# A change to a kernel

A Trainium2 kernel in raw Bass. Each change is traced through the code before it is run; then its result is given, and at the end why.

## The inputs

From the reference program:

~~~python
kernel_name = 'mk_decoder_preln_d1_seqx_r8_a9c4f9'
~~~

The reference program's inputs, by name, type and shape:

~~~text
x: float32 [32, 100, 256]
ctx_512: float32 [32, 1444, 64]
L0_attn_Wq: float32 [256, 256]
L0_attn_bq: float32 [256]
L0_attn_Wk: float32 [256, 256]
L0_attn_bk: float32 [256]
L0_attn_Wv: float32 [256, 256]
L0_attn_bv: float32 [256]
L0_attn_Wg: float32 [256, 256]
L0_attn_bg: float32 [256]
L0_attn_Wo: float32 [256, 256]
L0_attn_bo: float32 [256]
L0_attn_gn_w: float32 [256]
L0_attn_gn_b: float32 [256]
L0_attn_decay: float32 [16]
L0_xattn_Wq: float32 [2048, 256]
L0_xattn_w_kc_q: float32 [16, 128, 192]
L0_xattn_w_kc_kv: float32 [16, 128, 64]
L0_xattn_W_qr: float32 [16, 192, 64]
L0_xattn_W_kr: float32 [16, 64, 64]
L0_xattn_Wo: float32 [256, 2048]
L0_ffn_w1: float32 [704, 256]
L0_ffn_w2: float32 [704, 256]
L0_ffn_w3: float32 [256, 704]
~~~

## The kernel

This version passes the check below. Parts that the changes do not touch are left out, as marked.

~~~python
from contextlib import ExitStack
import numpy as np
import concourse.bass as bass
from concourse import mybir
F32 = mybir.dt.float32
F32R = mybir.dt.float32r
ALU = mybir.AluOpType
ACT = mybir.ActivationFunctionType
AX = mybir.AxisListType
B, S, E = 32, 100, 256
H, HD = 16, 16
L, DC = 1444, 64
K, DQ, R = 128, 192, 64
F = 704
P = 128
# ... lines 16 to 22 left out
        self.sem = ctx.enter_context(nc.semaphore(name))
# ... lines 24 to 51 left out
        for parity in (1, 0):
# ... lines 53 to 59 left out
        for parity in (1, 0):
# ... lines 61 to 64 left out
def phase_retention(nc, d, ahead):
    with ExitStack() as ctx:
        def sb(name, shape, dt=F32):
            return ctx.enter_context(nc.sbuf_tensor("a_" + name, shape, dt))
        def ps(name, shape):
            return ctx.enter_context(nc.psum_tensor("a_" + name, shape, F32))
# ... lines 71 to 123 left out
        ring = ps("ring", [P, 2, 512])
# ... lines 125 to 259 left out
        def _(act):
# ... lines 261 to 265 left out
            def copy_xnT(k):
                act.wait_ge(unit.sem, unit.at(k - 1, 10))
                for c in range(EC):
                    act.wait_ge(unit.sem, unit.at(k, c + 1))
                    act.copy(xh[:, c], ring[:, c, 0:GT]).then_inc(act_read.sem, 1)
            def copy_qk(k, w):
# ... lines 272 to 275 left out
                for c, (dst, u) in enumerate(((qT, 2), (qT, 3)) if w == 0 else ((kT, 4), (kT, 5))):
                    act.wait_ge(unit.sem, unit.at(k, u + 1))
                    act.activation(dst[:, c], ring[:, c, 0:GT], ACT.Identity,
# ... lines 279 to 284 left out
            def copy_attn(k, b):
                act.wait_ge(av_filled.sem, av_filled.at(k, b + 1))
                act.wait_ge(av_turned.sem, av_turned.at(k, b))
                act.copy(av[:], pav[:, 0:GT]).then_inc(av_copied.sem, 1)
            def copy_y(k):
                act.wait_ge(o_filled.sem, o_filled.at(k, 0))
                for c in range(EC):
                    act.wait_ge(y_turned.sem, y_turned.at(k, c + 1))
                    act.copy(yT[:, c], po[:, c, 0:GT]).then_inc(yT_copied.sem, 1)
# ... lines 294 to 321 left out
        def _(dve):
# ... lines 323 to 341 left out
            def split_low(k):
                dve.wait_ge(unit.sem, unit.at(k - 1, 10))
                for c in range(EC):
                    dve.wait_ge(act_read.sem, act_read.at(k, c + 1))
                    dve.tensor_tensor(xl[:, c], ring[:, c, 0:GT], xh[:, c].bitcast(F32),
# ... lines 347 to 351 left out
            def read_vg(k, parity, b):
                u = 6 + b
                dve.wait_ge(unit.sem, unit.at(k, u + 1))
                dve.tensor_tensor(vaug[:, parity, b, :, 0:HD],
                                  ring[0:S, u % 2, 0:E].rearrange("p (h e) -> p h e", h=H),
                                  bvg[:, 0:E].rearrange("p (h e) -> p h e", h=H),
                                  ALU.add).then_inc(dve_read.sem, 1)
                dve.tensor_tensor(z[:, parity, b], ring[0:S, u % 2, E:2 * E], bvg[:, E:2 * E],
# ... lines 360 to 482 left out
        def _(pe):
# ... lines 484 to 493 left out
            def turn_xn(k):
                for c in range(EC):
                    ring_free(k, c)
                    pe.wait_ge(xn_ready.sem, xn_ready.at(k, GB))
                    for b in range(GB):
                        mm = pe.transpose(ring[:, c, b * S:(b + 1) * S], xn[:, b, c * P:(c + 1) * P],
# ... lines 500 to 503 left out
            def project_qk(k, w):
                if w == 0:
                    pe.wait_ge(x_low.sem, x_low.at(k, EC))
                for c in range(EC):
# ... lines 508 to 510 left out
                    for n, (ww, xx, kc) in enumerate(parts):
                        mm = pe.matmul(ring[:, u % 2, 0:GT], ww[:, w, kc, c * P:(c + 1) * P], xx[:, kc],
                                       start=n == 0, stop=n == len(parts) - 1)
                    mm.then_inc(unit.sem, 1)
            def project_vg(k, b):
# ... lines 516 to 518 left out
                for n, (ww, xx, kc) in enumerate(parts):
                    mm = pe.matmul(ring[0:S, u % 2, :], xx[:, kc, b * S:(b + 1) * S], ww[:, kc],
# ... lines 521 to 599 left out
def replicate(a, rows):
    return np.ascontiguousarray(np.broadcast_to(a, (rows,) + a.shape))
# ... lines 602 to 628 left out
def phase_query_weights(nc, d, ahead, t):
    with ExitStack() as ctx:
        def sb(name, shape, dt=F32):
            return ctx.enter_context(nc.sbuf_tensor("w_" + name, shape, dt))
        def sem(name):
            return ctx.enter_context(nc.semaphore("w_" + name))
        wq, wkcq = ahead.wq, ahead.wkcq
        wqr = sb("wqr", [2 * R, HP, 3, P])
        wkr = sb("wkr", [2 * R, HP, 2 * DC])
        bank = ctx.enter_context(nc.psum_tensor("w_bank", [P, 8, 512], F32))
# ... lines 639 to 667 left out
        def _(act):
            for n in range(N_WC):
                h, c = n // EC, n % EC
                act.wait_ge(filled, n + 1)
                act.copy(t["wch"][:, c, h * DQ:(h + 1) * DQ], bank[:, n % 8, 0:DQ]).then_inc(split, 1)
        @block.vector
        def _(dve):
            for n in range(N_WC + HP):
                h, c = n // EC, n % EC
                dve.wait_ge(filled, n + 1)
                if n < N_WC:
                    dve.wait_ge(split, n + 1)
                    cols = slice(h * DQ, (h + 1) * DQ)
# ... lines 681 to 687 left out
def query_weights(ctx, nc):
    return {n: ctx.enter_context(nc.sbuf_tensor("q_" + n, shape, dt)) for n, shape, dt in (
        ("wch", [P, EC, H * DQ], F32R), ("wcl", [P, EC, H * DQ], F32R), ("ac", [P, H, 3, DC], F32),
        ("cosq", [P, 3, S], F32), ("sinq", [P, 3, S], F32))}
def phase_queries(nc, d, t, ahead):
    wch, wcl, ac, cosq, sinq = (t[n] for n in ("wch", "wcl", "ac", "cosq", "sinq"))
    with ExitStack() as ctx:
        def sb(name, shape, dt=F32):
            return ctx.enter_context(nc.sbuf_tensor("q_" + name, shape, dt))
        def ps(name, shape):
            return ctx.enter_context(nc.psum_tensor("q_" + name, shape, F32))
# ... lines 699 to 711 left out
        qs = sb("qs", [DC, 2, GB, 4, S])
# ... lines 713 to 770 left out
        def _(act):
            act.sem_inc(p_copied.sem, p_copied.credit)
            def copy_high(k, parity):
                act.wait_ge(q_filled.sem, q_filled.at(k - 2, MC))
                for c in range(EC):
                    act.wait_ge(xn_turned.sem, xn_turned.at(k, c + 1))
                    act.copy(xh[:, parity, c], pT[:, c, 0:GT]).then_inc(x_high.sem, 1)
            def slot(k, parity, more):
                for p in range(HP):
# ... lines 780 to 783 left out
                    for side in range(2):
                        cp = act.copy(qs[:, buf, :, 2 * (p % 2) + side],
                                      pp[DC * side:DC * side + DC, p % 2, 0:GT].rearrange("e (b s) -> e b s", b=GB))
# ... lines 787 to 792 left out
        def _(dve):
# ... lines 794 to 817 left out
            def table(t, c, rows):
                return t[rows, c].unsqueeze(1).broadcast_to([rows.stop - rows.start, GB, S])
            def rotate(k, p):
                full, top, bottom = slice(0, P), slice(0, DC), slice(DC, P)
# ... lines 822 to 825 left out
                for c, ops in enumerate(steps):
                    m = 3 * p + c
                    dve.wait_ge(q_filled.sem, q_filled.at(k, m + 1))
                    for rows, tab, to, place in ops:
                        mul = dve.tensor_tensor(
                            rot[to, p % 2, place].rearrange("e (b s) -> e b s", b=GB),
                            pq[rows, m % 4, 0:GT].rearrange("e (b s) -> e b s", b=GB), table(tab, c, rows), ALU.mult)
# ... lines 833 to 847 left out
        def _(pe):
# ... lines 849 to 858 left out
            def project(k, parity, m):
                pe.wait_ge(q_rotated.sem, q_rotated.at(k, m - 3))
                cols = slice(m * P, (m + 1) * P)
# ... lines 862 to 866 left out
            def absorb(k, p):
                pe.wait_ge(q_rotated.sem, q_rotated.at(k, 3 * p + 3))
                pe.wait_ge(p_copied.sem, p_copied.at(k, p - 1))
                for j in range(3):
                    for side in range(2):
                        mm = pe.matmul(pp[DC * side:DC * side + DC, p % 2, 0:GT], ac[:, 2 * p + side, j],
# ... lines 873 to 886 left out
def layout_queries(i):
    wqr = i["L0_xattn_W_qr"]
    cols = []
    for h in range(H):
        e = np.arange(P) if h % 2 == 0 else np.arange(DC, DQ)
        rest = np.arange(P, DQ) if h % 2 == 0 else np.arange(DC)
        rows = np.concatenate([e, (e + DQ // 2) % DQ, rest, (rest + DQ // 2) % DQ])
        cols.append(wqr[h][rows].T)
    wqr = np.stack(cols).reshape(2, HP, R, 3, P).transpose(0, 2, 1, 3, 4).reshape(2 * R, HP, 3, P)
    wkr = np.zeros((2, R, HP, 2, DC), np.float32)
# ... lines 897 to 903 left out
    return {
        "xWq": i["L0_xattn_Wq"], "w_kc_q": i["L0_xattn_w_kc_q"],
        "W_qrT": np.ascontiguousarray(wqr), "W_krT": wkr.reshape(2 * R, HP, 2 * DC),
# ... lines 907 to 911 left out
LREST = L - LFULL * LC
QROWS = H * S
MR = -(-QROWS // 13)
MR += MR % 2
MB = -(-QROWS // MR)
HALF = QROWS // 2
BANK = HALF // 2
PR = 4
def rows_of(c):
    return LFULL + (1 if c < LREST else 0)
def start_of(c):
    return c * LFULL + min(c, LREST)
def block_rows(r):
    return min(MR, QROWS - r * MR)
class Ring:
    def __init__(self, ctx, nc, name, units, last_units, last):
        self.index = {u: n for n, u in enumerate(units)}
        self.last_index = {u: n for n, u in enumerate(last_units)}
        self.last = last
        self.each = len(units) // 2
        assert len(units) % 2 == 0
        self.filled = [ctx.enter_context(nc.semaphore(f"{name}_filled{i}")) for i in range(2)]
        self.read = [ctx.enter_context(nc.semaphore(f"{name}_read{i}")) for i in range(2)]
    def place(self, n, unit):
        if isinstance(n, int) and n >= self.last:
            i = self.last_index[(n,) + unit]
            return i % 2, (self.last + 1) * self.each + i // 2 + 1
        i = self.index[unit]
        return i % 2, n * self.each + (self.each + i // 2 + 1)
def weights_for_cross(ctx, nc, d):
    ahead = Ahead(ctx, nc, "x")
    ahead.wkc = ahead.tensor("wkc", [K, H, DC], d["w_kc_kv"].rearrange("h k e -> k h e"))
    ahead.woT = ahead.tensor("woT", [K, H, E], d["xWoT"].rearrange("(h k) e -> k h e", k=K))
    ahead.ident = ahead.tensor("ident", [P, P], d["ident"])
    ahead.cosk = ahead.tensor("cosk", [LP, LC, DC], d["cosk"])
    ahead.sink = ahead.tensor("sink", [LP, LC, DC], d["sink"])
    return ahead
def phase_cross_attention(nc, d, ahead):
    with ExitStack() as ctx:
        def sb(name, shape, dt=F32):
            return ctx.enter_context(nc.sbuf_tensor("x_" + name, shape, dt))
        def ps(name, shape):
            return ctx.enter_context(nc.psum_tensor("x_" + name, shape, F32))
        def sig(name, each, credit=0):
            return Signal(ctx, nc, "x_" + name, each, credit)
        def transfer(name, amount, credit=0):
            return Transfer(ctx, nc, "x_" + name, credit, amount)
        ident, cosk, sink, wkc, woT = ahead.ident, ahead.cosk, ahead.sink, ahead.wkc, ahead.woT
        ones = sb("ones", [P, DC])
        wco = sb("wco", [P, H // 2, E])
        raw = sb("raw", [LP, 2, LC, DC])
        t1 = sb("t1", [LP, LC, DC])
        t2 = sb("t2", [LP, LC, DC])
        rotated = sb("rotated", [LP, LC, DC])
        kv = sb("kv", [LP, 2, LC, DC])
        ks = sb("ks", [LP, LC, 2 * DC])
        ka = sb("ka", [P, 2, L], F32R)
        kb = sb("kb", [P, 2, L], F32R)
        qraw = sb("qraw", [P, QROWS])
        qa = sb("qa", [P, 2, QROWS], F32R)
        qb = sb("qb", [P, 2, QROWS], F32R)
        mx = sb("mx", [MR, MB, 3])
        negm = sb("negm", [MR, MB])
        mrow = sb("mrow", [MB, MR], F32R)
        prob = sb("prob", [LP, PR, QROWS])
        acc = sb("acc", [LP, 2, QROWS])
        ctxs = sb("ctxs", [P, 2, BANK])
        dens = sb("dens", [P, 2, BANK])
        rden = sb("rden", [P, 2, BANK])
        ctxn = sb("ctxn", [P, 2, BANK])
        xr = sb("xr", [S, 2, E])
        x2 = sb("x2", [S, 2, E])
        psc = ps("scores", [P, 2, 2, 512])
        pav = ps("context", [P, 2, 512])
        ring = ps("ring", [P, 2, 512])
        ORDER = [("scores", j) for j in range(4)] + [("context", j) for j in range(2)]
        PIECES = len(ORDER)
        C_M = 10
        side = {(c, i): [] for c in range(LC) for i in range(PIECES)}
        for place, u in (((0, 1), ("kvT", 0)), ((0, 3), ("kvT", 1)), ((1, 1), ("kvT", 2)), ((1, 3), ("out",)),
# ... lines 992 to 999 stand in the diff
        beside = {c: [u for i in range(PIECES) for u in side[c, i]] for c in range(LC)}
        units = [u for c in range(LC) for u in beside[c]]
        ends = [("out",), ("den", 0), ("den", 1)]
        rg = Ring(ctx, nc, "x_ring", units, [(n,) + u for n in (B - 1, B, B + 1) for u in ends], B - 1)
        memset = sig("memset", 0)
        raw_zeroed = sig("raw_zeroed", 0)
        rows_set = sig("constant_rows_set", 0)
        wco_filled = sig("wco_filled", 0)
        wco_copied = sig("wco_copied", 0)
        q_loaded = transfer("q_loaded", 32)
        kv_loaded = transfer("kv_loaded", 32)
        xr_loaded = transfer("xr_loaded", 16, 16)
        m_stored = transfer("m_stored", 16)
        m_loaded = transfer("m_loaded", 16)
        x2_stored = transfer("x2_stored", 16, 32)
        rope_terms = sig("rope_terms", 3, 3)
        kv_roped = sig("kv_roped", 1, 1)
        q_high = sig("q_high", 1, 1)
        q_low = sig("q_low", 1, 1)
        kv_kept = sig("kv_kept", 1, 1)
        kv_high = sig("kv_high", 1, 1)
        kv_low = sig("kv_low", 1, 1)
        max_ready = sig("maxima_ready", 1, 1)
        rden_ready = sig("denominators_inverted", 4, 4)
        ctx_normed = sig("context_normed", 2, 2)
        s_filled = sig("scores_filled", 2 * LC)
        exp_done = sig("exp_done", 2 * LC, 2)
        av_done = sig("context_added", LC, 3)
        acc_done = sig("sums_added", LC - 1, 3)
        ctx_saved = sig("context_saved", 1)
        span = [(start_of(4 * i), start_of(4 * i + 3) + rows_of(4 * i + 3)) for i in range(3)]
        block = ctx.enter_context(nc.Block())
        N_MEMSET = 6
        def in_turn(eng, slot):
            slot(-1, 1, True)
            slot(0, 0, True)
            with eng.Fori(0, (B - 2) // 2) as i:
                for parity in (1, 0):
                    slot(i * 2 + (2 - parity), parity, True)
            slot(B - 1, 1, False)
        def is_at(n, value):
            return isinstance(n, int) and n == value
        @block.sync
        def _(sp):
            def load_kv(n, parity):
                wait(sp, kv_roped.sem, kv_roped.at(n - 3, 1))
                rows = d["ctx"][bass.ds(n, 1)].rearrange("b l e -> (b l) e")
                sp.dma_start(raw[0:LFULL, parity].rearrange("p c e -> p (c e)"),
                             rows[0:LFULL * LC].rearrange("(p c) e -> p (c e)", c=LC)).then_inc(kv_loaded.sems[parity], 16)
                sp.dma_start(raw[LFULL:LP, parity, 0:LREST].rearrange("p c e -> p (c e)"),
                             rows[LFULL * LC:L].rearrange("(p c) e -> p (c e)", c=LREST)
                             ).then_inc(kv_loaded.sems[parity], 16)
            def load_q(n, parity):
                wait(sp, q_low.sem, q_low.at(n - 2, 1))
                for rows in (slice(0, DC), slice(DC, P)):
                    sp.dma_start(qraw[rows], d["qp"][bass.ds(n, 1)].rearrange("b e n -> (b e) n")
                                 ).then_inc(q_loaded.sems[parity], 16)
            def load_xr(n, parity):
                bank, value = rg.place(n, ("out",))
                wait(sp, rg.read[bank], value)
                sp.dma_start(xr[:, parity], d["x1"][bass.ds(n, 1)].rearrange("b s e -> (b s) e")
                             ).then_inc(xr_loaded.sems[parity], 16)
            def store_x2(n, parity):
                bank, value = rg.place(n + 2, ("out",))
                sp.wait_ge(rg.read[bank], value)
                sp.dma_start(d["x2"][bass.ds(n, 1)].rearrange("b s e -> (b s) e"), x2[:, parity]
                             ).then_inc(x2_stored.sems[parity], 16)
            def load_m(n, parity):
                bank, value = rg.place(n - 1, ("mT",))
# ... lines 1069 to 1075 stand in the diff
                if ahead:
                    load_kv(n + 2, parity)
                    load_q(n + 2, parity)
                load_xr(n, parity)
                if store:
                    store_x2(n - 2, parity)
                load_m(n + 1, 1 - parity)
            for parity in range(2):
                sp.sem_inc(x2_stored.sems[parity], x2_stored.credit)
                sp.sem_inc(xr_loaded.sems[parity], xr_loaded.credit)
            load_q(0, 0)
            sp.wait_ge(raw_zeroed.sem, 1)
            load_kv(0, 0)
            load_kv(1, 1)
            load_q(1, 1)
            sp.wait_ge(memset.sem, N_MEMSET)
            sp.wait_ge(rows_set.sem, 3)
            load_m(0, 0)
            slot(0, 0, False)
            slot(1, 1, False)
            with sp.Fori(1, (B - 2) // 2) as i:
                for parity in range(2):
                    slot(i * 2 + parity, parity, True)
            slot(B - 2, 0, True, False)
            load_xr(B - 1, 1)
            store_x2(B - 3, 1)
            store_x2(B - 2, 0)
            store_x2(B - 1, 1)
            for parity in range(2):
                sp.wait_ge(x2_stored.sems[parity], x2_stored.done(B - 2 + parity, parity))
        @block.gpsimd
        def _(pool):
            pool.memset(raw[:], 0.0).then_inc(raw_zeroed.sem, 1)
            for t, v in ((ones[:], 1.0), (ctxn[:], 0.0), (acc[:], 1.0), (ctxs[:], 0.0), (xr[:], 0.0), (mx[:], 0.0)):
                pool.memset(t, v).then_inc(memset.sem, 1)
            pool.sem_inc(acc_done.sem, acc_done.credit)
# ... lines 1112 to 1120 stand in the diff
                bank, value = rg.place(n - 1, ("den", 1))
                pool.wait_ge(rg.filled[bank], value)
                for c in range(1, LC):
                    rows = rows_of(c)
                    pool.wait_ge(exp_done.sem, exp_done.at(n, 2 * c + 2))
                    first = prob[0:rows, 0] if c == 1 else acc[0:rows, parity]
                    if c > 1:
                        pool.wait_ge(acc_done.sem, acc_done.at(n, c - 1))
                    pool.tensor_tensor(acc[0:rows, parity], first, prob[0:rows, c % PR],
                                       ALU.add).then_inc(acc_done.sem, 1)
            in_turn(pool, slot)
        @block.scalar
        def _(act):
            act.sem_inc(exp_done.sem, exp_done.credit)
            def exponentials(n, c, u):
                rows = rows_of(c)
                if u == 0:
                    act.wait_ge(av_done.sem, av_done.at(n, c - 3))
                    act.wait_ge(acc_done.sem, acc_done.at(n, max(c - 4, 1) if c >= PR else c - 3))
                act.wait_ge(s_filled.sem, s_filled.at(n, 2 * c + u + 1))
                act.activation(prob[0:rows, c % PR, u * HALF:(u + 1) * HALF].rearrange("p (j s) -> p j s", j=2),
                               psc[0:rows, u, :, 0:BANK], ACT.Exp).then_inc(exp_done.sem, 1)
            def copy_turned(n, parity, i):
                if i == 0:
                    wait(act, s_filled.sem, s_filled.at(n, 0))
                bank, value = rg.place(n, ("kvT", i))
# ... lines 1147 to 1153 stand in the diff
                act.wait_ge(rg.filled[bank], value)
                act.copy(dens[:, j], ring[:, bank, 0:BANK]).then_inc(rg.read[bank], 1)
            def save_context(n):
                act.wait_ge(av_done.sem, av_done.at(n, 0))
                act.wait_ge(ctx_normed.sem, ctx_normed.at(n - 1, 2))
                act.copy(ctxs[:], pav[:, :, 0:BANK]).then_inc(ctx_saved.sem, 1)
            def slot(n, parity, more):
                if more:
                    act.wait_ge(kv_roped.sem, kv_roped.at(n, 1))
                    bank, value = rg.place(n - 1, ("kvT", 2))
                    wait(act, rg.filled[bank], value)
                    act.copy(ks[:, :, 0:DC].bitcast(F32R), rotated[:]).then_inc(kv_high.sem, 1)
                for c in range(LC):
                    if c == 1 and not is_at(n, -1) and not is_at(n, 0):
                        save_context(n)
                    for u in range(2):
                        if not is_at(n, -1):
                            exponentials(n, c, u)
                        if 2 * c + u in (0, 1, 2) and more:
                            copy_turned(n, 1 - parity, 2 * c + u)
                        if (c, u) in ((5, 0), (6, 0)):
                            save_den(n, c - 5)
                    if c == 1 and more:
                        wait(act, av_done.sem, av_done.at(n, 0))
                        act.copy(kv[:, 1 - parity], rotated[:]).then_inc(kv_kept.sem, 1)
            in_turn(act, slot)
            save_context(B)
            for j in range(2):
                save_den(B, j)
        @block.vector
        def _(dve):
            ahead.wait(dve)
            def rope(n, parity):
                dve.wait_ge(kv_loaded.sems[parity], kv_loaded.done(n + 1, parity))
                half = DC // 2
                dve.tensor_tensor(t1[:], raw[:, parity], cosk[:], ALU.mult).then_inc(rope_terms.sem, 1)
                for to, frm in ((slice(0, half), slice(half, DC)), (slice(half, DC), slice(0, half))):
                    dve.tensor_tensor(t2[:, :, to], raw[:, parity, :, frm], sink[:, :, to],
                                      ALU.mult).then_inc(rope_terms.sem, 1)
                wait(dve, kv_kept.sem, kv_kept.at(n - 1, 1))
                dve.wait_ge(rope_terms.sem, rope_terms.at(n, 3))
                dve.tensor_tensor(rotated[:], t1[:], t2[:], ALU.add).then_inc(kv_roped.sem, 1)
            def split_kv(n):
                dve.wait_ge(kv_high.sem, kv_high.at(n, 1))
                dve.tensor_tensor(ks[:, :, DC:2 * DC].bitcast(F32R), rotated[:], ks[:, :, 0:DC],
                                  ALU.subtract).then_inc(kv_low.sem, 1)
            def split_q(n, parity):
                dve.wait_ge(q_loaded.sems[parity], q_loaded.done(n + 1, parity))
# ... lines 1202 to 1208 stand in the diff
                dve.wait_ge(rg.read[bank], value)
                cols = slice(half * (BANK // 2), (half + 1) * (BANK // 2))
                dve.reciprocal(rden[:, j, cols], dens[:, j, cols]).then_inc(rden_ready.sem, 1)
            def normalise(n, j):
                wait(dve, ctx_saved.sem, ctx_saved.at(n, 0))
                dve.wait_ge(rden_ready.sem, rden_ready.at(n, 2 * j + 2))
                bank, value = rg.place(n, ("out",))
                dve.wait_ge(rg.filled[bank], value)
                dve.tensor_tensor(ctxn[:, j], ctxs[:, j], rden[:, j], ALU.mult).then_inc(ctx_normed.sem, 1)
            def output(n, parity):
                bank, value = rg.place(n, ("out",))
                dve.wait_ge(rg.filled[bank], value)
                wait(dve, xr_loaded.sems[parity], xr_loaded.done(n - 2, parity))
                wait(dve, x2_stored.sems[parity], x2_stored.done(n - 4, parity))
                dve.tensor_tensor(x2[:, parity], ring[0:S, bank, 0:E], xr[:, parity],
                                  ALU.add).then_inc(rg.read[bank], 1)
            def maximum(n, r, i):
                bank, value = rg.place(n, ("max", r, i))
                dve.wait_ge(rg.filled[bank], value)
                a, b = span[i]
                dve.tensor_reduce(mx[0:block_rows(r), r, i:i + 1], ring[0:block_rows(r), bank, 0:b - a], AX.X,
                                  ALU.max).then_inc(rg.read[bank], 1)
            def slot(n, parity, more, ahead):
                for c in range(LC):
                    if c == 0 and more:
                        split_kv(n)
                        split_q(n, 1 - parity)
                    for u in beside[c]:
                        if u[0] == "out":
                            output(n, parity)
                        elif u[0] == "max" and more:
                            maximum(n, u[1], u[2])
                        elif u[0] == "mT" and more:
                            bank, value = rg.place(n, u)
                            dve.wait_ge(rg.filled[bank], value)
                            dve.tensor_copy(mrow[:], ring[0:MB, bank, 0:MR]).then_inc(rg.read[bank], 1)
                    if c in (5, 6, 7, 8):
                        invert(n, (c - 5) // 2, (c - 5) % 2)
                    if c in (6, 8):
                        normalise(n, (c - 6) // 2)
                    if c == C_M - 1 and more:
                        for i in (1, 2):
                            bank, value = rg.place(n, ("max", MB - 1, i))
                            dve.wait_ge(rg.read[bank], value)
                        dve.tensor_reduce(negm[:], mx[:], AX.X, ALU.max, negate=True).then_inc(max_ready.sem, 1)
                    if c == LC - 1 and ahead:
                        rope(n + 1, parity)
            for h in range(H // 2):
                dve.wait_ge(wco_filled.sem, h + 1)
                dve.tensor_copy(wco[:, h], ring[:, h % 2, 0:E]).then_inc(wco_copied.sem, 1)
            dve.wait_ge(memset.sem, N_MEMSET)
            rope(-1, 0)
            slot(-1, 1, True, True)
            slot(0, 0, True, True)
            with dve.Fori(0, (B - 4) // 2) as i:
                for parity in (1, 0):
                    slot(i * 2 + (2 - parity), parity, True, True)
            slot(B - 3, 1, True, True)
            slot(B - 2, 0, True, False)
            slot(B - 1, 1, False, False)
            output(B, 0)
            for j in range(2):
                for half in range(2):
                    invert(B, j, half)
                normalise(B, j)
            output(B + 1, 1)
        @block.tensor
        def _(pe):
            ahead.wait(pe)
            pe.sem_inc(av_done.sem, av_done.credit)
            for h in range(H // 2):
                wait(pe, wco_copied.sem, h - 1)
                for s in range(2):
                    mm = pe.matmul(ring[DC * s:DC * s + DC, h % 2, 0:E], wkc[:, h + s * (H // 2)],
                                   woT[:, h + s * (H // 2)], start=True, stop=True)
                mm.then_inc(wco_filled.sem, 1)
            pe.wait_ge(wco_copied.sem, H // 2)
            pe.wait_ge(memset.sem, N_MEMSET)
            def scores(n, parity, c, u, j):
                rows, a = rows_of(c), start_of(c)
                cols = slice(u * HALF + j * BANK, u * HALF + (j + 1) * BANK)
                out = psc[0:rows, u, j, 0:BANK]
                if j == 0:
                    pe.wait_ge(exp_done.sem, exp_done.at(n, 2 * c + u - 1))
                pe.matmul(out, ka[:, parity, a:a + rows], qa[:, parity, cols], start=True, stop=False)
                if c == 0 and u == 0 and j == 0:
                    pe.wait_ge(m_loaded.sems[parity], m_loaded.done(n, parity))
                mm = pe.matmul(out, kb[:, parity, a:a + rows], qb[:, parity, cols], start=False, stop=True)
                if j == 1:
                    mm.then_inc(s_filled.sem, 1)
            def context(n, parity, c, j):
                rows = rows_of(c)
                if j == 0:
                    pe.wait_ge(exp_done.sem, exp_done.at(n, 2 * c + 2))
                if c == 0 and j == 0:
                    wait(pe, ctx_saved.sem, ctx_saved.at(n, 0))
                for s in range(2):
                    cols = slice(s * HALF + j * BANK, s * HALF + (j + 1) * BANK)
                    mm = pe.matmul(pav[DC * s:DC * s + DC, j, 0:BANK], kv[0:rows, parity, c],
                                   prob[0:rows, c % PR, cols], start=c == 0, stop=c == LC - 1)
                if j == 1:
                    mm.then_inc(av_done.sem, 1)
            def piece(n, parity, c, i):
                kind, which = ORDER[i]
                if kind == "scores":
                    scores(n, parity, c, which // 2, which % 2)
                elif c >= 1:
                    context(n, parity, c - 1, which)
                elif not is_at(n, 0):
                    context(n - 1, 1 - parity, LC - 1, which)
            def make(n, parity, u):
                bank, value = rg.place(n, u)
                wait(pe, rg.read[bank], value - 1)
                if u[0] == "kvT":
                    pe.wait_ge(kv_low.sem, kv_low.at(n, 1))
                    a = span[u[1]][0]
                    for c in range(4 * u[1], 4 * u[1] + 4):
                        rows, b = rows_of(c), start_of(c) - a
                        mm = pe.transpose(ring[:, bank, b:b + rows], ks[0:rows, c], ident[0:rows, 0:rows])
                elif u[0] == "den":
                    wait(pe, acc_done.sem, acc_done.at(n, 0))
                    for s in range(2):
                        cols = slice(s * HALF + u[1] * BANK, s * HALF + (u[1] + 1) * BANK)
                        mm = pe.matmul(ring[DC * s:DC * s + DC, bank, 0:BANK], ones[0:LP], acc[:, 1 - parity, cols],
                                       start=True, stop=True)
                elif u[0] == "out":
                    for h in range(H // 2):
                        if h % 4 == 0:
                            wait(pe, ctx_normed.sem, ctx_normed.at(n - 1, h // 4 + 1))
                        mm = pe.matmul(ring[0:S, bank, 0:E], ctxn[:, h // 4, (h % 4) * S:(h % 4 + 1) * S],
                                       wco[:, h], start=h == 0, stop=h == H // 2 - 1)
                elif u[0] == "max":
                    if u[1] == 0 and u[2] == 0:
# ... lines 1342 to 1349 stand in the diff
                    mm = pe.transpose(ring[0:MB, bank, 0:MR], negm[:], ident[0:MR, 0:MR])
                mm.then_inc(rg.filled[bank], 1)
            def slot(n, parity, more):
                if is_at(n, 0):
                    pe.wait_ge(rows_set.sem, 3)
                for c in range(LC):
                    for i in range(PIECES):
                        if not is_at(n, -1):
                            piece(n, parity, c, i)
                        for u in side[c, i]:
                            if more or u[0] in ("den", "out"):
                                make(n, parity, u)
            in_turn(pe, slot)
            for j in range(2):
                context(B - 1, 1, LC - 1, j)
            for u in ends:
                make(B, 0, u)
            make(B + 1, 1, ("out",))
def layout_cross(i):
    sin, cos = rope_tables(L, DC)
    half = DC // 2
    sin = np.concatenate([-sin[:, :half], sin[:, half:]], 1)
    def by_row(t):
        padded = np.concatenate([t, np.zeros((LP * LC - L, DC), np.float32)])
        out = padded[:LFULL * LC].reshape(LFULL, LC, DC)
        last = np.zeros((1, LC, DC), np.float32)
        last[0, :LREST] = t[LFULL * LC:]
        return np.ascontiguousarray(np.concatenate([out, last])).astype(np.float32)
    return {"ctx": i["ctx_512"], "cosk": by_row(cos), "sink": by_row(sin), "w_kc_kv": i["L0_xattn_w_kc_kv"],
            "xWoT": np.ascontiguousarray(i["L0_xattn_Wo"].T), "ident": np.eye(P, dtype=np.float32)}
FC = 6
FM = -(-F // FC)
FW_EPS = 1e-8
def hidden_rows(m):
    return min(FM, F - m * FM)
def weights_for_ffn(ctx, nc, d):
    ahead = Ahead(ctx, nc, "f")
    ahead.ident = ahead.tensor("ident", [P, P], d["ident"])
    ahead.w1 = ahead.tensor("w1", [P, EC, F], d["w1T"].rearrange("(c p) f -> p c f", p=P))
    ahead.w2 = ahead.tensor("w2", [P, EC, F], d["w2T"].rearrange("(c p) f -> p c f", p=P))
    return ahead
def phase_ffn(nc, d, ahead):
    with ExitStack() as ctx:
        def sb(name, shape, dt=F32):
            return ctx.enter_context(nc.sbuf_tensor("f_" + name, shape, dt))
        def ps(name, shape):
            return ctx.enter_context(nc.psum_tensor("f_" + name, shape, F32))
        def sig(name, each, credit=0):
            return Signal(ctx, nc, "f_" + name, each, credit)
        ident = ahead.ident
        ones = sb("ones", [P, P])
        mhalf = sb("mhalf", [S, GB])
        w = [ahead.w1, ahead.w2, sb("w3", [P, FC, E])]
        below = sb("below", [P, 2, FC * E])
        t12 = sb("t12", [P, 2, EC, F], F32R)
        t3 = sb("t3", [P, FC, E], F32R)
        part = sb("part", [P, 3, 24])
        total = sb("total", [P, 3])
        mean = sb("mean", [P, 3])
        thr = sb("thr", [P, 3])
        nthr = sb("nthr", [P, 3])
        x = sb("x", [S, 2, GB, E])
        stats = sb("stats", [S, GB, 6])
        mv = sb("mv", [S, GB, 2])
        veps = sb("veps", [S, GB])
        rstd = sb("rstd", [S, GB])
        xn = sb("xn", [S, GB, E])
        xh = sb("xh", [P, 2, EC, GT], F32R)
        xl = sb("xl", [P, 2, EC, GT], F32R)
        th = sb("th", [FM, 2, GT])
        hid = sb("hid", [FM, 2, GT])
        hh = sb("hh", [FM, 2, FC, GT], F32R)
        hl = sb("hl", [FM, 2, FC, GT], F32R)
        y = sb("y", [S, 2, GB, E])
        pT = ps("pT", [P, EC, 512])
        ph = ps("ph", [P, 2, 2, 512])
        po = ps("po", [P, 2, 512])
        loaded = sig("weights_loaded", 0)
        constants = sig("constants_set", 0)
        w3_zeroed = sig("w3_zeroed", 0)
# ... lines 1430 to 1502 left out
        def _(act):
            act.sem_inc(h_high.sem, h_high.credit)
            def copy_high(k, parity):
                act.wait_ge(h_filled.sem, h_filled.at(k - 2, FC))
                for c in range(EC):
                    act.wait_ge(xn_turned.sem, xn_turned.at(k, c + 1))
                    act.copy(xh[:, parity, c], pT[:, c, 0:GT]).then_inc(x_high.sem, 1)
            def slot(k, parity, more):
                for m in range(FC):
# ... lines 1512 to 1519 left out
                    act.copy(hh[0:n, parity, m], hid[0:n, m % 2]).then_inc(h_high.sem, 1)
# ... lines 1521 to 1665 left out
def build(nc, d):
    for name, shape in (("x1", (B, S, E)), ("x2", (B, S, E)), ("qp", (B, DC, QROWS)), ("m", (2, MB, MR))):
# ... lines 1668 to 1698 left out
~~~

## The check

Each version is built for the chip and then run in the instruction-level simulator with its race detector on. The run must end, and the outputs must be finite and agree with the reference within bounds. A version can fail by a data race, a semaphore race, a deadlock, NaN or inf, wrong values, a read of memory that it has not written, or a refusal by the build. The simulator fills memory that was never written with NaN and refuses most reads of bytes that still belong to an earlier tile.

## Change 1, to the kernel above

~~~diff
--- before.py
+++ after.py
@@ -992,8 +992,8 @@
                          ((C_M, 2), ("mT",)), ((4, 5), ("den", 0)), ((5, 5), ("den", 1))):
             side[place].append(u)
         maxima = iter([("max", m // 3, m % 3) for m in range(3 * MB)])
-        for c, at_pieces in ((2, (0, 1, 1, 2, 3, 3)), (3, (0, 1, 1, 2, 3, 3)), (4, (0, 1, 1, 2, 3, 3)), (5, (0, 1, 2, 3)),
-                             (6, (0, 1, 2, 3)), (7, (0, 1, 2, 3)), (8, (0, 1, 2, 3)), (9, (0, 1, 1, 2, 3))):
+        for c, at_pieces in ((2, (1, 1, 3, 3, 5, 5)), (3, (1, 1, 3, 3, 5, 5)), (4, (1, 1, 3, 3, 5, 5)), (5, (1, 1, 3, 3)),
+                             (6, (1, 1, 3, 3)), (7, (1, 1, 3, 3)), (8, (1, 1, 3, 3)), (9, (1, 1, 3, 3, 5))):
             for i in at_pieces:
                 side[c, i].append(next(maxima))
         assert next(maxima, None) is None
@@ -1069,7 +1069,7 @@
                 sp.wait_ge(rg.read[bank], value)
                 sp.dma_start(d["m"][parity], mrow[:].bitcast(F32)).then_inc(m_stored.sems[parity], 16)
                 sp.wait_ge(m_stored.sems[parity], m_stored.done(n, parity))
-                sp.dma_start(qb[DC:DC + 1, parity].bitcast(F32),
+                sp.dma_start(qb[0:1, parity].bitcast(F32),
                              d["m"][parity].rearrange("r m -> (r m)")[0:QROWS].unsqueeze(0)
                              ).then_inc(m_loaded.sems[parity], 16)
             def slot(n, parity, store, ahead=True):
@@ -1112,9 +1112,9 @@
             pool.wait_ge(raw_zeroed.sem, 1)
             pool.wait_ge(memset.sem, N_MEMSET)
             for t in (kb, qb):
-                pool.memset(t[DC:P].bitcast(F32), 0.0).then_inc(rows_set.sem, 1)
+                pool.memset(t[0:DC].bitcast(F32), 0.0).then_inc(rows_set.sem, 1)
             pool.wait_ge(rows_set.sem, 2)
-            pool.memset(kb[DC:DC + 1].bitcast(F32), 1.0).then_inc(rows_set.sem, 1)
+            pool.memset(kb[0:1].bitcast(F32), 1.0).then_inc(rows_set.sem, 1)
             def slot(n, parity, more):
                 if is_at(n, -1):
                     return
@@ -1147,7 +1147,7 @@
                 act.wait_ge(rg.filled[bank], value)
                 a, b = span[i]
                 act.copy(ka[:, parity, a:b], ring[:, bank, 0:b - a])
-                act.copy(kb[0:DC, parity, a:b], ring[0:DC, bank, 0:b - a]).then_inc(rg.read[bank], 1)
+                act.copy(kb[DC:P, parity, a:b], ring[0:DC, bank, 0:b - a]).then_inc(rg.read[bank], 1)
             def save_den(n, j):
                 wait(act, ctx_normed.sem, ctx_normed.at(n - 1, j + 1))
                 bank, value = rg.place(n, ("den", j))
@@ -1202,7 +1202,7 @@
                 wait(dve, s_filled.sem, s_filled.at(n, 0))
                 dve.tensor_copy(qa[:, parity], qraw[:]).then_inc(q_high.sem, 1)
                 dve.wait_ge(q_high.sem, q_high.at(n, 1))
-                dve.tensor_tensor(qb[0:DC, parity], qraw[0:DC], qa[0:DC, parity].bitcast(F32),
+                dve.tensor_tensor(qb[DC:P, parity], qraw[DC:P], qa[DC:P, parity].bitcast(F32),
                                   ALU.subtract).then_inc(q_low.sem, 1)
             def invert(n, j, half):
                 bank, value = rg.place(n, ("den", j))
@@ -1342,8 +1342,9 @@
                         pe.wait_ge(q_low.sem, q_low.at(n, 1))
                     a, b = span[u[2]]
                     r = u[1]
+                    rows, keys = ((slice(0, DC), ka), (slice(DC, P), kb))[(3 * r + u[2]) % 2]
                     mm = pe.matmul(ring[0:block_rows(r), bank, 0:b - a],
-                                   qa[:, 1 - parity, r * MR:r * MR + block_rows(r)], ka[:, 1 - parity, a:b],
+                                   qa[rows, 1 - parity, r * MR:r * MR + block_rows(r)], keys[rows, 1 - parity, a:b],
                                    start=True, stop=True)
                 else:
                     pe.wait_ge(max_ready.sem, max_ready.at(n, 1))
~~~

### Trace

1. The hunks, in order.
 - Hunk 1 moves the 39 maxima among the pieces: c=2..4 go from (0,1,1,2,3,3) to (1,1,3,3,5,5), c=5..8 to (1,1,3,3), c=9 to (1,1,3,3,5). It touches `side`, `beside`, `units`, and so ring banks and counts of `rg.filled`/`rg.read`.
 - Hunk 2: the row of maxima is loaded to `qb[0:1]` instead of `qb[64:65]`.
 - Hunk 3: the Pool memsets of `kb` and `qb` go to rows 0:64, and the row of ones to `kb[0:1]`.
 - Hunk 4: `kb[DC:P]` takes `ring[0:DC]`.
 - Hunk 5: the low part of q goes to `qb[DC:P]` from `qraw[DC:P]` and `qa[DC:P]`.
 - Hunk 6: a maximum matmul contracts 64 rows: `qa[0:64]`·`ka[0:64]` for even index, `qa[64:128]`·`kb[64:128]` for odd.

2. Hunks 2 to 5: is the score still the same sum? `ks` holds high in columns 0:64 and low in 64:128, so after the transpose ring rows 0:64 are high. `load_q` puts q in both halves of `qraw`. Thus `ka`·`qa` is (high+low)·qhigh as before, rows 64:128 of `kb`·`qb` give high·qlow, and row 0 gives 1·m. Rows 1:63 are zero in both from `pool.memset(t[0:DC]...)`. The load of row 0 follows `sp.wait_ge(rows_set.sem, 3)`. The tensor_tensor has all SBUF operands starting at partition 64, one quadrant, so no mixed-quadrant case arises. The sum is unchanged.

3. Hunk 6: do both halves of keys hold data by then? `kb[64:128]` is written by the copy that carries `.then_inc(rg.read[bank], 1)`. The ring positions are kvT0=0, kvT1=1, kvT2=2, out=3, max0=4. In `make`, kvT2 waits for the read of kvT0, out for that of kvT1, and max0 (bank 0) for that of kvT2, so PE has waited on all three. `qa[64:128]` is written before `q_low`, on which the wait at `q_low.at(n, 1)` stands.
 The maximum now omits low·qhigh. It is only a softmax shift, one row shared by all key chunks, so it cancels in exact arithmetic. Row tiles 0 and 64 alternate; successive writes into one ring bank are separated by a read wait, which meets the rule for different row tiles.

4. Hunk 1, counts. MR = 124, MB = 13, maxima = 39. The new list has 6+6+6+4·4+5 = 39. LC is 12 from `span`, and units total 3+1+39+1+2 = 46, even, so `each` = 23 and the assert holds.

5. Hunk 1, order within a place. `side[place].append(u)` runs for the fixed units first, den0 at (4,5) and den1 at (5,5); maxima are appended later. So side[4,5] = [den0, max16, max17].
 Positions: c=2 holds max0..5 at 4..9; c=3 holds max6..11 at 10..15; c=4 holds max12..15 at 16..19, den0 at 20, max16 at 21, max17 at 22. Then c=5 has max18..21 at 23..26 and den1 at 27. Bank is i % 2: den0 is in bank 0, max16 in bank 1, max17 in bank 0.
 Earlier den0 stood last in c=4 at position 22, and the next bank-0 unit, position 24, was the second max of c=5, at (5,1).

6. Question: who reads den0, and can that read come before PE issues max17? `make` begins with `wait(pe, rg.read[bank], value - 1)`. For max17 at n=0, `place` gives 0·23 + 23 + 11 + 1 = 35, so PE needs `rg.read[0]` ≥ 34. Slot -1 contributes 23 on bank 0; in slot 0 positions 0,2,...,18 contribute ten, giving 33. The 34th is den0's read.
 That read is `act.copy(dens[:, j], ring[:, bank, 0:BANK]).then_inc(rg.read[bank], 1)` in `save_den(n, 0)`, called under `if (c, u) in ((5, 0), (6, 0))`. DVE skips "den" units in its loop, so nothing else adds it. max16 is in bank 1 and cannot fill the count.

7. What precedes `save_den(0, 0)` on ACT? In the same iteration, `exponentials(n, c, u)` for c=5, u=0 comes first, with `act.wait_ge(s_filled.sem, s_filled.at(n, 2 * c + u + 1))`: the eleventh score group of slot 0.
 That increment is by `scores(0, ..., 5, 0, 1)`, which PE issues as piece (5,1). The PE loop runs piece (4,5), then all of side[4,5], and only then c=5. By (4,5) PE has issued c=0..4, ten increments. So PE waits at max17 for ACT's read of den0, while ACT waits for a score group that PE issues after max17. `Signal.at` is not printed, but the count is per group, and `sig("scores_filled", 2 * LC)` gives it no credit.

8. Does any earlier slot escape or fail sooner? At n=-1 ACT runs no exponentials, since `if not is_at(n, -1)` guards them, so `save_den(-1, 0)` needs only den0 filled. PE gets max17 through there. In slot 0, `exponentials` is live, and the cycle is closed whatever the timing. Before the change, the bank-0 unit after den0 came after piece (5,1), by which the eleventh group was issued; that was the ordering which kept it open.

9. The second denominator, den1 at position 27 (bank 1), is last in c=5. The next bank-1 unit is position 29, max23 at (6,1), after the scores piece (6,1), so its `save_den` at (6,0) is reachable. That place would close safely; only (4,5) has two maxima after a den in one piece.

10. Weighing: the layout swap and the half-row maxima hold up. The move of maxima to piece 5 of c=4 puts a bank-0 unit behind den0 ahead of the scores that ACT must first consume. PE and ACT block on each other in slot 0, on every schedule, before any output is stored. The forecast is a deadlock.

Verdict before the run: it deadlocks (chance of passing: 3 in 100).

### Result

The version deadlocked.

~~~text
DeadlockException: Deadlock detected!
simulate(): machine quiescent with 54 timeline(s) still parked — deadlock:
  core 0 I-5153: parked on SemWait { wait: SyncWait { sync_type: semaphore, id: 180, ant_name: Some("x_ring_read1"), wait_mode: sem_ge_imm, wait_value: Some(46), wait_reg: None }, receive_overhead_ns: 0 }
  core 0 I-5322: parked on SemWait { wait: SyncWait { sync_type: semaphore, id: 209, ant_name: Some("x_exp_done"), wait_mode: sem_ge_imm, wait_value: Some(14), wait_reg: None }, receive_overhead_ns: 8 }
  core 0 I-5620: parked on SemWait { wait: SyncWait { sync_type: semaphore, id: 208, ant_name: Some("x_scores_filled"), wait_mode: sem_ge_imm, wait_value: Some(11), wait_reg: None }, receive_overhead_ns: 8 }
  core 0 I-6375: parked on SemWait { wait: SyncWait { sync_type: semaphore, id: 177, ant_name: Some("x_ring_filled0"), wait_mode: sem_ge_imm, wait_value: Some(35), wait_reg: None }, receive_overhead_ns: 7 }
[cut]
~~~

## Trying a fix

Step 6 of the trace found this. ACT's `x_scores_filled` ≥ 11 is its step 7; DVE's `x_ring_filled0` ≥ 35 is `max17`, which PE never issues; PE's own line is cut. Both c=4 maxima must precede `den0`; piece 4 keeps them paired.

~~~diff
--- before.py
+++ after.py
@@ -993,5 +993,5 @@
             side[place].append(u)
         maxima = iter([("max", m // 3, m % 3) for m in range(3 * MB)])
-        for c, at_pieces in ((2, (1, 1, 3, 3, 5, 5)), (3, (1, 1, 3, 3, 5, 5)), (4, (1, 1, 3, 3, 5, 5)), (5, (1, 1, 3, 3)),
+        for c, at_pieces in ((2, (1, 1, 3, 3, 5, 5)), (3, (1, 1, 3, 3, 5, 5)), (4, (1, 1, 3, 3, 4, 4)), (5, (1, 1, 3, 3)),
                              (6, (1, 1, 3, 3)), (7, (1, 1, 3, 3)), (8, (1, 1, 3, 3)), (9, (1, 1, 3, 3, 5))):
             for i in at_pieces:
~~~

The maxima of c=4 take positions 16 to 21 and `den0` position 22. The next unit in bank 0 is position 24, made after piece (5, 1), which fills the eleventh score group. The 39 maxima and 46 units stay, in the ring order of the passing kernel. The remaining risk is a race or a value fault in the swapped halves of `kb` and `qb`, hidden until now; the printed waits cover them. Chance of passing: 88 in 100.

The patched version passed the check.

The run confirms that the cycle in slot 0 is gone, and that the moved rows and half-row maxima hold in the simulator; the patched version was not run on a chip. It is a cure: no wait is added and the pairs stay. It gives up piece 5 for `max16` and `max17`. "Both c=4 maxima must precede `den0`" is too strong: by recount, moving one to piece 4 puts `den0` at 21 and its successor, 23, at (5,1); this was not run.

## Why change 1 failed

The rule: a unit that reuses a ring bank may be issued only where the read it waits for needs nothing that PE issues later. Before the change, position 24, the second maximum of c=5 at (5,1), kept that order. The Trainium skill's page "Debugging Trainium Hangs" names unsatisfiable semaphore waits as a cause; the order is in the code, so a chip would hang too (not run).

The trace in hindsight. Steps 6 and 7 decided it, and they hold. Recounted: 39 maxima, 46 units, `each` 23, 33 reads of bank 0 before that of `den0`. Step 7 rested on the unprinted `Signal.at`; the message's count of score groups settles it. The deadlock alone did not settle the moved rows or the half-row maxima of steps 2 and 3; the patched version keeps those lines, which clears them in the simulator only.

To carry over. When units that share a two-bank ring are moved between pieces of a loop, find for each unit the next one in its bank and check that the read it waits for can happen on the other engine before anything the producer issues later.
